# A change to a kernel

A Trainium2 kernel in raw Bass. Each change is traced through the code before it is run; then its result is given, and at the end why.

## The inputs

From the reference program:

~~~python
kernel_name = 'mk_xattn_seq_d1_seqx_r4_17b4b7'
_drawn_inputs = setup_inputs
def setup_inputs(seed: int=0):
    np.random.seed(seed)
    _w = jnp.asarray
    def _rec_inputs():
        import jax
        import jax.numpy as jnp
        _rk = jax.random.key(seed)
        x = -0.000719 + 1.001 * jax.random.normal(jax.random.fold_in(_rk, 1), (8, 512, 320), jnp.float32)
        _lenS = 512 - jax.random.randint(jax.random.fold_in(_rk, 7), (8,), 0, max(1, 512 // 4) + 1, jnp.int32)
        _lenS2 = 512 - jax.random.randint(jax.random.fold_in(_rk, 8), (8,), 0, max(1, 512 // 4) + 1, jnp.int32)
        _ctx_2048P = jax.random.normal(jax.random.fold_in(_rk, 11), (8, 16, 512), jnp.float32)
        _ctx_2048c = jax.random.dirichlet(jax.random.fold_in(_rk, 511), 0.3 * jnp.ones((16,), jnp.float32), (8, 512))
        _ctx_2048t = jnp.einsum('bsk,bkd->bsd', _ctx_2048c, _ctx_2048P)
        _ctx_2048t = _ctx_2048t * jax.lax.rsqrt(jnp.mean(jnp.square(_ctx_2048t)) + 1e-12) * 0.953939
        ctx_2048 = 0.00257118 + 0.99863 * (_ctx_2048t + 0.3 * jax.random.normal(jax.random.fold_in(_rk, 611), (8, 512, 512), jnp.float32))
        fside_S_0 = jax.random.uniform(jax.random.fold_in(_rk, 12), (512,), jnp.float32, 0.0, 0.999706)
        return (x, ctx_2048, fside_S_0)
    x, ctx_2048, fside_S_0 = _rec_inputs()
    def _L0_xattn_setup():
        import jax, jax.numpy as jnp
        import numpy as np
        HEADS = 20
        NUM_TOKENS = 4
        IP_SCALE = 1.0
        SEM_SCALE = 0.5
        RESCALE = 1.0
        EPS = 1e-12
        def _l2norm(x, axis=-1):
            n = jnp.sqrt(jnp.sum(x * x, axis=axis, keepdims=True))
            return x / jnp.maximum(n, EPS)
        key = jax.random.key(seed)
        ks = jax.random.split(key, 10)
        B, S, C = (2, 256, 320)
        T, E = (81, 512)
        inp = {'hidden_states': jax.random.normal(ks[0], (B, S, C), jnp.float32), 'encoder_hidden_states': jax.random.normal(ks[1], (B, T, E), jnp.float32), 'spatial_mask': jax.random.uniform(ks[2], (S,), jnp.float32), 'W_q': jax.random.normal(ks[3], (C, C), jnp.float32) * C ** (-0.5), 'W_k': jax.random.normal(ks[4], (E, C), jnp.float32) * E ** (-0.5), 'W_v': jax.random.normal(ks[5], (E, C), jnp.float32) * E ** (-0.5), 'W_k_ip': jax.random.normal(ks[6], (E, C), jnp.float32) * E ** (-0.5), 'W_v_ip': jax.random.normal(ks[7], (E, C), jnp.float32) * E ** (-0.5), 'W_out': jax.random.normal(ks[8], (C, C), jnp.float32) * C ** (-0.5), 'b_out': jnp.zeros((C,), jnp.float32)}
        return inp
    _L0_xattn_all = _L0_xattn_setup()
    _L0_xattn_in = {k: v for k, v in _L0_xattn_all.items() if k in ('W_q', 'W_k', 'W_v', 'W_k_ip', 'W_v_ip', 'W_out', 'b_out')}
    del _L0_xattn_all
    return {'x': x, 'ctx_2048': ctx_2048, 'fside_S_0': fside_S_0, 'L0_xattn_W_q': _L0_xattn_in['W_q'], 'L0_xattn_W_k': _L0_xattn_in['W_k'], 'L0_xattn_W_v': _L0_xattn_in['W_v'], 'L0_xattn_W_k_ip': _L0_xattn_in['W_k_ip'], 'L0_xattn_W_v_ip': _L0_xattn_in['W_v_ip'], 'L0_xattn_W_out': _L0_xattn_in['W_out'], 'L0_xattn_b_out': _L0_xattn_in['b_out']}
def setup_inputs(seed=0):
    import zlib
    import numpy as np
    out = dict(_drawn_inputs(seed))
    spreads = {'L0_xattn_b_out': (0.0, 0.1)}
    factors = {}
    for name, (base, spread) in spreads.items():
        noise = np.random.default_rng([zlib.crc32(name.encode()), seed]).standard_normal(out[name].shape)
        drawn = base * np.exp(spread * noise) if base else spread * noise
        out[name] = jnp.asarray(drawn.astype(out[name].dtype))
    for name, factor in factors.items():
        out[name] = (out[name] * factor).astype(out[name].dtype)
    return out
~~~

## The kernel

This version passes the check below. Parts that the changes do not touch are left out, as marked.

~~~python
import concourse.bass as bass
from concourse import mybir
from contextlib import ExitStack
def xattn_kernel(
    nc: bass.Bass,
    x: bass.AP,
    ctx: bass.AP,
    spatial_mask: bass.AP,
    w_q: bass.AP,
    w_k: bass.AP,
    w_v: bass.AP,
    w_k_ip: bass.AP,
# ... lines 13 to 16 left out
):
# ... lines 18 to 23 left out
    B, S, C = x.shape
    E = ctx.shape[2]
    N_IP = 4
    T = ctx.shape[1] - N_IP
    H = 20
    D = C // H
# ... lines 30 to 33 left out
    P = 128
    ST = S // P
    TT = 4
    TP = T // TT
    ET = E // P
    CT = [(c, min(P, C - c)) for c in range(0, C, P)]
    NC = len(CT)
    HIP = H * N_IP
    ALLIP = B * N_IP
# ... lines 43 to 47 left out
    U_COLS = [T - TP * k for k in range(TT)]
    GH = [T * k for k in range(TT)]
    UL = [T * TT + sum(U_COLS[:k]) for k in range(TT)]
# ... lines 51 to 53 left out
    HEADS = B * H
    UNITS = HEADS * ST
# ... lines 56 to 63 left out
    with stack:
        def sb(name, shape, dt):
            return stack.enter_context(nc.sbuf_tensor(name, shape, dt))
        def sem(name):
            return stack.enter_context(nc.semaphore(name))
        ident = sb("ident", [P, P], fp32)
        ident16 = sb("ident16", [P, P], fp16)
        ones_row = sb("ones_row", [1, P], fp32)
        headmask = sb("headmask", [P, NC, H], fp32)
        mask_col = sb("mask_col", [P, ST], fp32)
        wq = sb("wq", [P, 2, NC, C], fp16)
        wk = sb("wk", [P, 2, ET, C], fp16)
        wvx = sb("wvx", [P, 2, ET, C + N_IP], fp16)
# ... lines 77 to 82 stand in the diff
        reduced = sb("reduced", [P, HEADS, ST, RCOLS], fp32)
        norms = sb("norms", [P, UNITS], fp32)
        x_sb = sb("x_sb", [P, 2, ST, C], fp32)
        u_sb = sb("u_sb", [TP, 2, U_ALL], fp16)
# ... lines 87 to 98 left out
        work = sb("work", [P, 2 * NC * S], fp32)
        late = sb("late", [P, 2 * NC * 3 * S // 2], fp32)
        parts = late[:, :].bitcast(bf16).rearrange("p (t a s) -> p t a s", t=2 * NC, a=3)
        q_full = work[:, 0:NC * S].rearrange("p (c s) -> p c s", c=NC)
        resid = work[:, NC * S:2 * NC * S].rearrange("p (r s) -> p r s", r=3)
        resid_v = sb("resid_v", [TP, 2, C], fp32)
        sem_raw = sb("sem_raw", [TP, TT, N_IP], fp32)
        sem_res = sb("sem_res", [TP, 2, TT, N_IP], fp32)
# ... lines 107 to 109 left out
        w_sums = sb("w_sums", [P, 3], fp32)
# ... lines 111 to 114 left out
        w_row = sb("w_row", [1, 3], fp32)
# ... lines 116 to 118 left out
        def carve(parts_n, n):
            a = spare[0:parts_n, taken[0]:taken[0] + n]
            taken[0] += n
            assert taken[0] <= HEADS * ST * RCOLS
            return a
        ctx_sb = carve(TP, TT * E).rearrange("p (k e) -> p k e", k=TT)
        ctx_t = carve(P, ET * T).bitcast(fp16).rearrange("p (a e t) -> p a e t", a=2, e=ET)
        x_t = carve(P, NC * S).bitcast(fp16).rearrange("p (a c s) -> p a c s", a=2, c=NC)
        wv_raw = carve(P, ET * C).rearrange("p (e c) -> p e c", e=ET)
# ... lines 128 to 134 stand in the diff
        wq_raw = weight[:, :, :].rearrange("p a t -> p (a t)")[:, 0:NC * C].rearrange("p (m c) -> p m c", m=NC)
        w_squares = [late[:, n * ET * C:(n + 1) * ET * C].rearrange("p (e c) -> p e c", c=C) for n in range(3)]
        ip_squares = late[0:ALLIP, 3 * ET * C:3 * ET * C + E]
        NS, U = 2 * ST * C, H * ST
# ... lines 139 to 144 stand in the diff
        norm_tmp = [over_probs[:, 2 * ST * HIP + n * U:2 * ST * HIP + (n + 1) * U] for n in range(7)]
        ip_stat3 = sb("ip_stat3", [P, 2 * ST * H], fp32)
        ip_probs_t = sb("ip_probs_t", [96, 2, S], fp32)
        over_kip = kip_bd[:, :, :, :].rearrange("p m b c -> p (m b c)")
        y_sb = over_kip[:, 0:ST * C].rearrange("p (s c) -> p s c", s=ST)
        ip_probs = over_kip[:, ST * C:ST * C + 2 * ST * HIP].rearrange("p (a s c) -> p a s c", a=2, s=ST)
        bank = [stack.enter_context(nc.psum_tensor(f"bank{j}", [P, 512], fp32)) for j in range(8)]
        def bank16(j):
            return bank[j][:, :].bitcast(fp16)
        GT_COL = [0, 0, P, 3 * P]
        S_BANK, PT_BANK, Y_BANK, O_BANK = 0, 2, 4, 6
# ... lines 156 to 163 left out
        wout_loaded = sem("wout_loaded")
        w_sums_ready = sem("w_sums_ready")
        w_top_ready = sem("w_top_ready")
        w_root_ready = sem("w_root_ready")
        w_row_ready = sem("w_row_ready")
        w_hi_split = sem("w_hi_split")
        w_split = sem("w_split")
        top_ready = sem("top_ready")
        top_root_ready = sem("top_root_ready")
# ... lines 173 to 178 stand in the diff
        bank_filled = [sem(f"bank_filled{j}") for j in range(8)]
        bank_drained = [sem(f"bank_drained{j}") for j in range(8)]
        x_loaded = sem("x_loaded")
        ctx_loaded = sem("ctx_loaded")
        x_reloaded = [sem(f"x_reloaded{par}") for par in range(2)]
        sumsq_ready = sem("sumsq_ready")
        row_max_ready = sem("row_max_ready")
        scale_row_ready = sem("scale_row_ready")
        q_full_ready = sem("q_full_ready")
        hi_split = sem("hi_split")
        mid_split = sem("mid_split")
        parts_split = sem("parts_split")
# ... lines 191 to 210 left out
        norms_done = sem("norms_done")
        out_filled = sem("out_filled")
        out_drained = sem("out_drained")
# ... lines 214 to 229 left out
        FIRST_USES = [0, 0, 0, 0, 0, 0, 0, 4]
        IP_USES, IP_AFTER = [1, 1, 1, 1, 0, 0, 0, 0], 2
        USES = [3, 3, 3, 3, 3, 3, 3, 4]
        R1 = 3
        RV = 2
# ... lines 235 to 257 stand in the diff
        SPLIT = [(0, 0), (0, 1), (1, 0)]
        IN_TILES = NC + ET
        CONSTS = 13
        def apart(eng):
            eng.sem_inc(unwatched, 1)
        block = stack.enter_context(nc.Block())
        @block.sync
        def _(sp):
# ... lines 266 to 269 left out
            for b in range(B):
                sp.dma_start(ip_rows[b * N_IP:(b + 1) * N_IP, 0, :], ctx[b, T:T + N_IP, :]).then_inc(ip_loaded, 16)
            sp.dma_start(wk_ip, w_k_ip.rearrange("(e p) c -> p e c", p=P)).then_inc(ip_weights_loaded, 16)
            sp.dma_start(wv_ip, w_v_ip.rearrange("(e p) c -> p e c", p=P)).then_inc(ip_weights_loaded, 16)
            def store_batch(b):
                for t in range(2 * NC):
                    c0, cn = CT[t % NC]
                    sp.wait_ge(parts_split, R1 + 2 * NC * b + t + 1)
# ... lines 278 to 285 left out
                sp.wait_ge(bank_drained[GT_JOB[0]], use(GT_JOB, b))
                sp.wait_ge(bank_drained[G_JOB[-1][0]], use(G_JOB[-1], b))
                sp.dma_start(u_parts[b], u_sb[:, 1, :]).then_inc(u_saved, 16)
            def next_batch(b):
                sp.wait_ge(bank_filled[XT_JOB[-1][0]], use(XT_JOB[-1], b))
                sp.dma_start(x_sb[:, 0], x_in[b + 1]).then_inc(x_loaded, 16)
                sp.wait_ge(bank_filled[CT_JOB[-1][0]], use(CT_JOB[-1], b))
                sp.dma_start(ctx_sb, ctx_in[b + 1]).then_inc(ctx_loaded, 16)
                store_batch(b)
            next_batch(0)
            with sp.Fori(1, B - 1) as b:
                next_batch(b)
            def load_u(b, par):
                sp.dma_start(u_sb[:, par, :], u_parts[b]).then_inc(u_loaded, 16)
            def load_heads(b, i, blk, free):
                for r in range(RING):
                    rows = bass.ds(i * (RING * D) + r * D, D)
                    if free:
# ... lines 304 to 342 left out
            sp.wait_ge(bank_filled[XT_JOB[-1][0]], use(XT_JOB[-1], B - 1))
# ... lines 344 to 353 left out
        def _(pool):
            nc.gpsimd.memset(ident[:, :], 0.0).then_inc(consts_made, 1)
            nc.gpsimd.memset(ident16[:, :], 0.0).then_inc(consts_made, 1)
            nc.gpsimd.memset(headmask[:, :, :], 1.0).then_inc(consts_made, 1)
            nc.gpsimd.memset(ones_row[:, :], 1.0).then_inc(consts_made, 1)
# ... lines 359 to 362 left out
            nc.gpsimd.memset(wvx[:, :, :, C:C + N_IP], 0.0).then_inc(consts_made, 1)
# ... lines 364 to 368 left out
            nc.gpsimd.affine_select(out=headmask[:, :, :], in_=headmask[:, :, :], compare_op=ALU.is_ge, fill=0.0,
                                    base=0, pattern=[[P, NC], [-D, H]], channel_multiplier=1).then_inc(consts_made, 1)
            pool.wait_ge(consts_made, 12)
# ... lines 372 to 384 stand in the diff
                    pool.wait_ge(mid_split, 2 * NC * b + t + 1)
                    nc.gpsimd.tensor_tensor(parts[0:cn, t, 2, 0:n], resid[0:cn, t % R1, 0:n], parts[0:cn, t, 1, 0:n],
                                            ALU.subtract).then_inc(parts_split, 1)
                for k in range(TT):
                    j = V_JOB[k]
                    v_k = v_sb[:, :, k, :]
                    r_k = resid_v[:, k % RV, :].rearrange("p (h d) -> p h d", d=D)
                    pool.wait_ge(bank_drained[j[0]], use(j, b))
                    apart(pool)
                    nc.gpsimd.tensor_copy(v_k[:, :, VW_PART:VW_PART + D], r_k).then_inc(v_mid_split, 1)
                    pool.wait_ge(v_mid_split, TT * b + k + 1)
                    nc.gpsimd.tensor_tensor(v_k[:, :, 2 * VW_PART:2 * VW_PART + D], r_k,
                                            v_k[:, :, VW_PART:VW_PART + D], ALU.subtract).then_inc(v_split, 1)
                pool.wait_ge(v_hi_split, TT * (b + 1))
                apart(pool)
                def sem_part(a):
                    return v_sb[:, :, :, a * VW_PART + D:(a + 1) * VW_PART]
                def to_heads(src):
                    return src.unsqueeze(1).broadcast_to([TP, H, TT, N_IP])
                src = sem_raw[:, :, :]
                for a in range(3):
                    nc.gpsimd.tensor_copy(sem_part(a), to_heads(src)).then_inc(sem_step, 1)
                    if a < 2:
                        pool.wait_ge(sem_step, 5 * b + 2 * a + 1)
                        nc.gpsimd.tensor_tensor(sem_res[:, a], src, sem_part(a)[:, 0, :, :],
                                                ALU.subtract).then_inc(sem_step, 1)
# ... lines 411 to 419 stand in the diff
                nc.gpsimd.tensor_tensor(weight[:, st % 2, :], probs[:, st, :], half_hi[:, st % 2, :], ALU.subtract)\
                  .then_inc(weight_ready, 1)
            def reduce_head(g, slot):
                pool.wait_ge(out_drained, 2 + 2 * g + 2)
                apart(pool)
# ... lines 425 to 443 left out
            pool.wait_ge(head_reduced, 2 + HEADS)
            def step(b, par, free):
                if free:
                    pool.wait_ge(text_t_filled, (NC + 1) * (b - 1))
                    apart(pool)
                    apart(pool)
                pool.wait_ge(inv_sum_ready, b + 1)
                apart(pool)
                red_b = reduced[:, bass.ds(b * H, H), :, 0:D]
                inv_b = inv_sum[:, par, :].rearrange("p (h s) -> p h s", s=ST)
                nc.gpsimd.tensor_tensor(text[:, par].rearrange("p s (h d) -> p h s d", d=D), red_b,
                                        inv_b.unsqueeze(3).broadcast_to([P, H, ST, D]), ALU.mult)\
                  .then_inc(text_ready, 1)
# ... lines 457 to 462 left out
        def _(act):
# ... lines 464 to 472 left out
            def scale_root(b):
                act.wait_ge(top_ready, b + 1)
                nc.scalar.activation(top[:, 1, :], top[:, 0, :], ACT.Sqrt, scale=IN_TOP ** -2).then_inc(top_root_ready, 1)
# ... lines 476 to 492 left out
            def batch(b, first, last):
# ... lines 494 to 511 left out
                def middle(t):
                    j, cn = (Q_JOB + K_JOB)[t], CT[t % NC][1]
                    n = S if t < NC else T
                    act.wait_ge(bank_drained[j[0]], use(j, b))
                    nc.scalar.activation(parts[0:cn, t, 1, 0:n], resid[0:cn, t % R1, 0:n], ACT.Copy).then_inc(mid_split, 1)
                act.wait_ge(parts_saved, 1 + 16 * 2 * NC * b)
                for t in range(2 * NC):
                    j, c0, cn = (Q_JOB + K_JOB)[t], *CT[t % NC]
                    act.wait_ge(bank_filled[j[0]], use(j, b))
                    if t < NC:
                        nc.scalar.activation(q_full[0:cn, t, :], bank[j[0]][0:cn, 0:S], ACT.Identity,
                                             scale=scale[0:cn, Q_COL:Q_COL + 1]).then_inc(q_full_ready, 1)
# ... lines 524 to 534 left out
                for k in range(TT):
                    j = V_JOB[k]
                    v_k = v_sb[:, :, k, :]
                    act.wait_ge(bank_filled[j[0]], use(j, b))
                    nc.scalar.activation(v_k[:, :, 0:D], bank[j[0]][0:TP, 0:C].rearrange("p (h d) -> p h d", d=D), ACT.Identity,
                                         scale=scale[0:TP, V_COL:V_COL + 1])
                    nc.scalar.activation(sem_raw[:, k, :], bank[j[0]][0:TP, C:C + N_IP], ACT.Identity,
                                         scale=scale[0:TP, SEM_COL:SEM_COL + 1]).then_inc(v_hi_split, 1)
                    if k == 0:
                        middle(2 * NC - 1)
                act.wait_ge(bank_filled[IPS_JOB[0]], use(IPS_JOB, b))
                apart(act)
# ... lines 547 to 554 stand in the diff
                    act.wait_ge(bank_filled[j[0]], use(j, b))
                    nc.scalar.activation(u_sb[:, 1, GH[k] + k * TP:GH[k] + T], bank[j[0]][0:TP, 0:n], ACT.Copy,
                                         scale=GRAM_SCALE).then_inc(gram_hi_split, 1)
                    if n > TP:
                        if k >= 2:
# ... lines 560 to 574 stand in the diff
            def exp(v, st, free):
                act.wait_ge(row_max_found, v + 1)
                if free:
                    act.wait_ge(norms_done, v - 1)
                nc.scalar.activation(probs[:, st, :], bank[S_BANK + st % 2][:, 0:T], ACT.Exp, bias=neg_max[:, st:st + 1])\
                  .then_inc(probs_ready, 1)
            def halve(v, st):
                act.wait_ge(probs_ready, v + 1)
                act.wait_ge(weight_ready, v + 1)
                nc.scalar.activation(half_hi[:, st % 2, :], probs[:, st, :], ACT.Copy, scale=0.5).then_inc(half_ready, 1)
# ... lines 585 to 588 left out
            def drain_out(g, pair, slot):
                act.wait_ge(out_filled, 2 * g + pair + 1)
                act.wait_ge(head_reduced, g + 1)
                nc.scalar.activation(out_raw[:, 2 * slot + pair].rearrange("p u c -> p (u c)"),
                                     bank[O_BANK + pair][:, 0:2 * VCOLS], ACT.Copy).then_inc(out_drained, 1)
# ... lines 594 to 605 left out
            with act.Fori(1, HEADS // 2) as g2:
                for slot in range(2):
                    head_steps(2 * g2 + slot, slot, False)
            hi(UNITS - 1, (ST - 1) % 2)
            for pair in range(2):
# ... lines 611 to 639 stand in the diff
                dve.wait_ge(sumsq_ready, (TT + ST) * (b + 1))
                nc.vector.tensor_reduce(row_max[0:TP, 0:1], sumsq[0:TP, 0:TT], AX.X, ALU.max)
                nc.vector.tensor_reduce(row_max[:, 1:2], sumsq[:, TT:TT + ST], AX.X, ALU.max).then_inc(row_max_ready, 1)
            def find_top(job, job_b, b):
                dve.wait_ge(bank_filled[job[0]], use(job, job_b))
                nc.vector.tensor_reduce(top[:, 0, :], bank[job[0]][0:1, 0:2 * P].rearrange("p (a t) -> p a t", a=2), AX.X, ALU.max)\
                  .then_inc(bank_drained[job[0]], 1)
                dve.wait_ge(bank_drained[job[0]], use(job, job_b))
                nc.vector.tensor_scalar(top[:, 0, :], top[:, 0, :], TINY, None, ALU.max).then_inc(top_ready, 1)
            def make_scales(b):
# ... lines 650 to 656 left out
                nc.vector.scalar_tensor_tensor(scale_row[:, 6:7], bound[:, 0:1], 2.0 * PROB_SCALE / GRAM_SCALE, bound[:, 0:1],
                                               ALU.mult, ALU.mult).then_inc(scale_row_ready, 1)
            def spread_scales(job, job_b, b):
                dve.wait_ge(bank_filled[job[0]], use(job, job_b))
# ... lines 661 to 663 left out
            nc.vector.memset(wq_raw[CT[-1][1]:P, NC - 1, :], 0.0).then_inc(wq_padded, 1)
# ... lines 665 to 667 left out
            for n, raw, loaded, count in ((2, wq_raw, wq_loaded, 32), (0, wk_raw, wk_loaded, 16), (1, wv_raw, wv_loaded, 16)):
                dve.wait_ge(loaded, count)
                nc.vector.scalar_tensor_tensor(w_squares[n][:, 0:raw.shape[1], :], raw, 1.0, raw, ALU.mult, ALU.mult,
                                               accum_out=w_sums[:, n:n + 1]).then_inc(w_sums_ready, 1)
# ... lines 672 to 675 left out
            nc.vector.tensor_reduce(w_top[:, 0, :], bank[W_TOP[0]][0:1, 0:3 * P].rearrange("p (a t) -> p a t", a=3), AX.X, ALU.max)\
              .then_inc(bank_drained[W_TOP[0]], 1)
            dve.wait_ge(bank_drained[W_TOP[0]], use(W_TOP, 0))
# ... lines 679 to 681 left out
            nc.vector.reciprocal(w_row[:, :], w_top[:, 1, :]).then_inc(w_row_ready, 1)
            nc.vector.tensor_scalar(w_top[:, 2, 0:1], w_top[:, 1, 0:1], SCALE, None, ALU.mult).then_inc(w_row_ready, 1)
            nc.vector.tensor_copy(w_top[:, 2, 1:2], w_top[:, 1, 1:2]).then_inc(w_row_ready, 1)
            dve.wait_ge(w_row_ready, 3)
            make_scales(0)
            dve.wait_ge(bank_filled[W_SCALE[0]], use(W_SCALE, 0))
            nc.vector.tensor_copy(w_scale[:, :], bank[W_SCALE[0]][:, 0:3]).then_inc(bank_drained[W_SCALE[0]], 1)
# ... lines 689 to 694 left out
            def ip_norms():
# ... lines 696 to 703 left out
                nc.vector.tensor_scalar(ip_stat[:, 5:6], ip_stat[:, 4:5], 0.5, EPS, ALU.mult, ALU.max).then_inc(ip_step, 1)
                dve.wait_ge(ip_step, 5)
                nc.vector.reciprocal(ip_stat[:, 6:7], ip_stat[:, 5:6]).then_inc(ip_step, 1)
                dve.wait_ge(ip_step, 6)
                nc.vector.tensor_scalar(ip_rows[:, 1, :], ip_rows[:, 0, :], ip_stat[:, 6:7], None, ALU.mult).then_inc(ip_step, 1)
            def ip_tokens():
# ... lines 710 to 724 stand in the diff
                    dve.wait_ge(in_hi_split, IN_TILES * b + t + 1)
                    if t < NC:
                        cn = CT[t][1]
                        nc.vector.scalar_tensor_tensor(x_t[0:cn, 1, t, :], bank[j[0]][0:cn, 0:S], scale[0:cn, X_COL:X_COL + 1],
                                                       x_t[0:cn, 0, t, :], ALU.mult, ALU.subtract).then_inc(bank_drained[j[0]], 1)
                    else:
                        nc.vector.scalar_tensor_tensor(ctx_t[:, 1, t - NC, :], bank[j[0]][:, 0:T], scale[:, CTX_COL:CTX_COL + 1],
                                                       ctx_t[:, 0, t - NC, :], ALU.mult, ALU.subtract).then_inc(bank_drained[j[0]], 1)
# ... lines 733 to 736 left out
                def residual(t):
                    j, c0, cn = (Q_JOB + K_JOB)[t], *CT[t % NC]
                    n, col = (S, Q_COL) if t < NC else (T, K_COL)
                    dve.wait_ge(hi_split, 2 * NC * b + t + 1)
                    dve.wait_ge(parts_split, 2 * NC * b + t + 1)
# ... lines 742 to 830 left out
            ELEM = 13
            def elem(b, par, free):
                step = ELEM * b
# ... lines 834 to 866 left out
                nc.vector.tensor_tensor(ip_probs[:, par].rearrange("p s (h n) -> p h s n", n=N_IP),
                                        exp3.rearrange("p (h s) n -> p h s n", s=ST),
                                        stat.rearrange("p (h s) -> p h s", s=ST).unsqueeze(3).broadcast_to([P, H, ST, N_IP]),
                                        ALU.mult).then_inc(ip_probs_ready, 1)
# ... lines 871 to 892 left out
        def _(pe):
            pe.wait_ge(consts_made, CONSTS)
            def row(job, cols, n, i):
                return nc.tensor.transpose(bank[job[0]][0:1, i * P:i * P + n], cols[0:n, i:i + 1], ident[0:n, 0:n])
            def tops(job, job_b, b):
                pe.wait_ge(row_max_ready, b + 1)
                row(job, row_max, P, 0)
                row(job, row_max, P, 1).then_inc(bank_filled[job[0]], 1)
            def scales(job, job_b, b):
                pe.wait_ge(bank_drained[job[0]], use(job, job_b) - 1)
# ... lines 903 to 919 stand in the diff
                    last = nc.tensor.transpose(bank[0][:, e * ALLIP:(e + 1) * ALLIP], ip_rows[:, 0, e * P:(e + 1) * P],
                                               ident[0:ALLIP, 0:ALLIP])
                last.then_inc(bank_filled[0], 1)
                pe.wait_ge(ip_step, 7)
                pe.wait_ge(bank_drained[1], ip_use(1) - 1)
                for e in range(ET):
                    last = nc.tensor.transpose(bank[1][:, e * ALLIP:(e + 1) * ALLIP], ip_rows[:, 1, e * P:(e + 1) * P],
                                               ident[0:ALLIP, 0:ALLIP])
                last.then_inc(bank_filled[1], 1)
                pe.wait_ge(ip_weights_loaded, 32)
                pe.wait_ge(bank_drained[0], ip_use(0))
                for j, w in ((2, wk_ip), (3, wv_ip)):
                    pe.wait_ge(bank_drained[j], ip_use(j) - 1)
                    for m, (c0, cn) in enumerate(CT):
                        for e in range(ET):
# ... lines 935 to 949 stand in the diff
                    if not isinstance(count, int) or count > 0:
                        pe.wait_ge(bank_drained[job[0]], count)
                def products(out, terms):
                    n = 0
                    for stationary, moving in terms:
                        for a, m in SPLIT:
                            n += 1
                            last = nc.tensor.matmul(out, stationary(a), moving(m), start=(n == 1), stop=(n == len(SPLIT) * len(terms)))
# ... lines 958 to 961 left out
                for c, (c0, cn) in enumerate(CT):
                    j = XT_JOB[c]
                    for s in range(ST):
                        last = nc.tensor.transpose(bank[j[0]][0:cn, s * P:(s + 1) * P], x_sb[:, 0, s, c0:c0 + cn], ident[:, :])
                    last.then_inc(bank_filled[j[0]], 1)
                pe.wait_ge(ctx_loaded, 16 * (b + 1))
                for e in range(ET):
                    j = CT_JOB[e]
                    free(j)
                    for k in range(TT):
                        last = nc.tensor.transpose(bank[j[0]][:, k * TP:(k + 1) * TP], ctx_sb[:, k, e * P:(e + 1) * P],
# ... lines 973 to 978 stand in the diff
                    pe.wait_ge(bank_drained[XT_JOB[-1][0]], use(XT_JOB[-1], b))
                    free(j)
                    products(bank[j[0]][0:cn, 0:S],
                             [(lambda a, c=c, rn=rn: wq[0:rn, a, c, c0:c0 + cn], lambda a, c=c, rn=rn: x_t[0:rn, a, c, :])
                              for c, (r0, rn) in enumerate(CT)]).then_inc(bank_filled[j[0]], 1)
                if first:
                    pe.wait_ge(w_split, 2)
                pe.wait_ge(bank_drained[CT_JOB[-1][0]], use(CT_JOB[-1], b))
                for m, (c0, cn) in enumerate(CT):
                    j = K_JOB[m]
                    free(j)
                    products(bank[j[0]][0:cn, 0:T],
                             [(lambda a, e=e: wk[:, a, e, c0:c0 + cn], lambda a, e=e: ctx_t[:, a, e, :])
                              for e in range(ET)]).then_inc(bank_filled[j[0]], 1)
                if first:
                    ip_tokens()
                if first:
                    pe.wait_ge(w_split, 3)
                pe.wait_ge(ip_cols_ready, b + 1)
                for k in range(TT):
                    j = V_JOB[k]
                    free(j)
# ... lines 1001 to 1006 stand in the diff
                    products(bank[j[0]][0:TP, 0:U_COLS[k]],
                             [(lambda a, e=e: ctx_t[:, a, e, k * TP:(k + 1) * TP], lambda a, e=e: ctx_t[:, a, e, k * TP:T])
                              for e in range(ET)]).then_inc(bank_filled[j[0]], 1)
                gram(0)
                free(TOP_JOB)
                if last_batch:
# ... lines 1013 to 1028 stand in the diff
                    pe.sem_inc(bank_filled[SCALE_JOB[0]], 1)
                else:
                    scales(SCALE_JOB, b, b + 1)
                gram(2)
                gram(3)
                free(GT_JOB)
                pe.wait_ge(gram_hi_split, TT * b + TT - 1)
                for k in range(1, TT):
                    for i in range(k):
                        last = nc.tensor.transpose(bank16(GT_JOB[0])[0:TP, GT_COL[k] + i * P:GT_COL[k] + i * P + TP],
# ... lines 1039 to 1045 stand in the diff
            for j in range(8):
                pe.wait_ge(bank_drained[j], end_of_phase1(j))
            def scores(r, st, blk, u, free):
                if st == 0:
                    pe.wait_ge(head_loaded[r], 16 * 10 * (blk + 1))
                if free:
# ... lines 1052 to 1054 left out
            def transposes(st, u):
                pe.wait_ge(probs_ready, u + 1)
                for k in range(TT):
                    last = nc.tensor.transpose(bank[PT_BANK + st % 2][0:TP, k * P:(k + 1) * P],
                                               probs[:, st, k * TP:(k + 1) * TP], ident[:, :])
                last.then_inc(probs_t_filled, 1)
            def unit(j, u, blk, par, ahead):
# ... lines 1062 to 1068 left out
                pe.wait_ge(norms_done, u + 1)
                if st % 2 == 0:
                    pe.wait_ge(out_drained, BLK // 2 * blk + j // 2 + 1)
                for k in range(TT):
# ... lines 1073 to 1075 left out
                    last = nc.tensor.matmul(y[:, k * TP:T], hi_k, u_sb[:, par, UL[k]:UL[k] + U_COLS[k]], start=False,
                                            stop=(k == TT - 1))
                last.then_inc(quad_filled, 1)
                pe.wait_ge(lo_ready, u + 1)
                for k in range(TT):
                    last = nc.tensor.matmul(o, probs_lo[:, st % 2, k * P:(k + 1) * P], v_ring[:, r, k, :], start=False,
                                            stop=(k == TT - 1))
                if st % 2 == 1:
                    last.then_inc(out_filled, 1)
# ... lines 1085 to 1090 left out
            with pe.Fori(0, B // 2 - 1) as pair:
                for par in range(2):
                    pe.wait_ge(u_loaded, 16 * (2 * pair + par + 1))
                    apart(pe)
                    with pe.Fori(0, BLOCKS) as i:
                        heads(BLOCKS * (2 * pair + par) + i, par, False)
            pe.wait_ge(u_loaded, 16 * (B - 1))
            with pe.Fori(0, BLOCKS) as i:
                heads(BLOCKS * (B - 2) + i, 0, False)
            pe.wait_ge(u_loaded, 16 * B)
# ... lines 1101 to 1108 stand in the diff
                    pe.wait_ge(text_t_ready, (NC + 1) * b)
                for c, (c0, cn) in enumerate(CT):
                    for s in range(ST):
                        last = nc.tensor.transpose(bank[c][0:cn, s * P:(s + 1) * P], text[:, par, s, c0:c0 + cn], ident[:, :])
                    last.then_inc(text_t_filled, 1)
                pe.wait_ge(ip_probs_ready, b + 1)
                for s in range(ST):
                    last = nc.tensor.transpose(bank[NC][0:HIP, s * P:(s + 1) * P], ip_probs[:, par, s, :], ident[:, :])
                last.then_inc(text_t_filled, 1)
            def project(b, par, free):
                pe.wait_ge(text_t_ready, (NC + 1) * (b + 1))
                for s in range(ST):
                    if free:
                        pe.wait_ge(y_ready, ST * (b - 1) + s + 1)
                    y = bank[4 + s][:, 0:C]
                    for c, (c0, cn) in enumerate(CT):
                        nc.tensor.matmul(y, text_t[0:cn, par, c, s * P:(s + 1) * P], wout[0:cn, c, :], start=(c == 0), stop=False)
# ... lines 1126 to 1131 stand in the diff
            with pe.Fori(1, B // 2) as pair:
                text_transposes(2 * pair, 0, True)
                project(2 * pair - 1, 1, True)
                text_transposes(2 * pair + 1, 1, True)
                project(2 * pair, 0, True)
# ... lines 1137 to 1154 left out
~~~

## The check

Each version is built for the chip and then run in the instruction-level simulator with its race detector on. The run must end, and the outputs must be finite and agree with the reference within bounds. A version can fail by a data race, a semaphore race, a deadlock, NaN or inf, wrong values, a read of memory that it has not written, or a refusal by the build. The simulator fills memory that was never written with NaN and refuses most reads of bytes that still belong to an earlier tile. The race detector takes semaphore waits and drains, with what follows from them, as order. Queue order serves between TensorE's matmuls and transposes, except in the row-tile case below; on another engine it does not order a compute instruction's write after an earlier compute instruction's read, whatever the distance. It also counts as data races, when nothing orders them, two engines on one PSUM bank and 32-partition quadrant, reads included; two matmuls from different row tiles of one tiling mode into one bank and quadrant; and two Pool instructions in which different Q7 cores both read or both write the same 16 partitions, the cores being counted from each operand's start partition. A wait on an engine's compute instruction covers its earlier compute instructions. Most reads of SBUF or PSUM bytes last written under another tensor's name are refused, padding included.

## Change 1, to the kernel above

~~~diff
--- before.py
+++ after.py
@@ -77,6 +77,7 @@
         wout = sb("wout", [P, NC, C], fp32)
         kip_bd = sb("kip_bd", [P, NC, B, HIP], fp32)
         ip_scores = sb("ip_scores", [P, B, H, ST, N_IP], fp32)
+        vip = sb("vip", [P, NC, ALLIP], fp32)
         vw = sb("vw", [96, B, C], fp32)
         scale = sb("scale", [P, 6], fp32)
         norm_scale = sb("norm_scale", [P, B], fp32)
@@ -128,7 +129,7 @@
         ipn_t = carve(P, ET * ALLIP).bitcast(fp16).rearrange("p (a e i) -> p a e i", a=2, e=ET)
         wk_ip = carve(P, ET * C).rearrange("p (e c) -> p e c", e=ET)
         wv_ip = carve(P, ET * C).rearrange("p (e c) -> p e c", e=ET)
-        vip_bd = carve(P, NC * B * HIP).rearrange("p (m b c) -> p m b c", m=NC, b=B)
+        kip_batch = carve(P, NC * HIP).rearrange("p (m c) -> p m c", m=NC)
         ip_rows = carve(ALLIP, 2 * E).rearrange("p (a e) -> p a e", a=2)
         ip_t = carve(P, ET * ALLIP).rearrange("p (e i) -> p e i", e=ET)
         wk_raw = probs[:, :, :].rearrange("p s t -> p (s t)")[:, 0:ET * C].rearrange("p (e c) -> p e c", e=ET)
@@ -139,6 +140,7 @@
         text = late[:, 0:NS].rearrange("p (a s c) -> p a s c", a=2, s=ST)
         square, root = (late[:, NS + n * UNITS:NS + (n + 1) * UNITS] for n in range(2))
         inv_sum = late[:, NS + 2 * UNITS:NS + 2 * UNITS + 2 * U].rearrange("p (a u) -> p a u", a=2)
+        vip_bd = work[:, 0:NC * B * HIP].rearrange("p (m b c) -> p m b c", m=NC, b=B)
         text_t = work[:, :].rearrange("p (a c s) -> p a c s", a=2, c=NC)
         over_probs = probs[:, :, :].rearrange("p s t -> p (s t)")
         fused, ip_exp = (over_probs[:, n * ST * HIP:(n + 1) * ST * HIP] for n in range(2))
@@ -173,6 +175,10 @@
         in_hi_split = sem("in_hi_split")
         ipn_hi_split = sem("ipn_hi_split")
         ip_cols_ready = sem("ip_cols_ready")
+        kip_ready = sem("kip_ready")
+        vip_bd_ready = sem("vip_bd_ready")
+        vw_filled = sem("vw_filled")
+        vw_ready = sem("vw_ready")
         late_loaded = sem("late_loaded")
         ip_step = sem("ip_step")
         ip_root = sem("ip_root")
@@ -235,23 +241,21 @@
         Q_JOB = [(0, 2), (1, 2), (2, 2)]
         XT_JOB = [(0, 1), (1, 1), (2, 1)]
         CT_JOB = [(3, 1), (4, 1), (5, 1), (6, 1)]
-        TOP_JOB, SCALE_JOB = (7, 1), (7, 3)
+        TOP_JOB, SCALE_JOB = (7, 2), (7, 3)
         W_TOP, TOP_0, W_SCALE, SCALE_0 = (7, -3), (7, -2), (7, -1), (7, 0)
         K_JOB = [(3, 2), (4, 2), (5, 2)]
         V_JOB = [(6, 2), (2, 3), (0, 3), (1, 3)]
-        IPS_JOB = (7, 2)
+        IPS_JOB = (7, 1)
         G_JOB, GT_JOB = [(4, 3), (5, 3), (6, 3), (7, 4)], (3, 3)
         def use(job, b):
             j, n = job
             if isinstance(b, int) and b == 0:
                 return FIRST_USES[j] + n + (IP_USES[j] if n > IP_AFTER else 0)
-            return FIRST_USES[j] + IP_USES[j] + 1 + USES[j] * b + n
+            return FIRST_USES[j] + IP_USES[j] + USES[j] * b + n
         def ip_use(j):
             return FIRST_USES[j] + IP_AFTER + 1
-        def vw_use(j):
-            return FIRST_USES[j] + IP_USES[j] + USES[j] + 1
         def end_of_phase1(j):
-            return FIRST_USES[j] + IP_USES[j] + 1 + USES[j] * B
+            return FIRST_USES[j] + IP_USES[j] + USES[j] * B
         CTX_COL, X_COL, K_COL, V_COL, SEM_COL, Q_COL = range(6)
         IN_TOP = 2.0 ** 14
         GRAM_SCALE = GRAM_TOP / IN_TOP ** 2
@@ -372,13 +376,26 @@
             nc.gpsimd.affine_select(out=headmask[:, :, :], in_=headmask[:, :, :], compare_op=ALU.is_ge, fill=0.0,
                                     base=D - 1, pattern=[[-P, NC], [D, H]], channel_multiplier=-1)\
               .then_inc(consts_made, 1)
+            def block_diagonal(bd, src):
+                for m in range(NC):
+                    tokens = src[:, m, :].rearrange("p (b n) -> p b n", b=B)
+                    last = nc.gpsimd.tensor_tensor(
+                        bd[:, m].rearrange("p b (h n) -> p b h n", n=N_IP), tokens.unsqueeze(2).broadcast_to([P, B, H, N_IP]),
+                        headmask[:, m, :].unsqueeze(1).unsqueeze(3).broadcast_to([P, B, H, N_IP]), ALU.mult)
+                return last
             pool.sem_inc(parts_split, R1)
             pool.sem_inc(v_split, RV)
             pool.sem_inc(head_reduced, 2)
             pool.sem_inc(weight_ready, 2)
             for saved in (parts_saved, v_saved, u_saved):
                 pool.sem_inc(saved, 1)
-            def batch(b):
+            def batch(b, first):
+                if first:
+                    pool.wait_ge(bank_drained[2], ip_use(2))
+                else:
+                    pool.wait_ge(bank_filled[IPS_JOB[0]], use(IPS_JOB, b - 1))
+                apart(pool)
+                nc.gpsimd.tensor_copy(kip_batch, kip_bd[:, :, b, :]).then_inc(kip_ready, 1)
                 for t in range(2 * NC):
                     cn = CT[t % NC][1]
                     n = S if t < NC else T
@@ -411,9 +428,12 @@
                         pool.wait_ge(sem_step, 5 * b + 2 * a + 2)
                         apart(pool)
                         src = sem_res[:, a]
-            batch(0)
+            batch(0, True)
             with pool.Fori(1, B) as b:
-                batch(b)
+                batch(b, False)
+            pool.wait_ge(bank_filled[IPS_JOB[0]], use(IPS_JOB, B - 1))
+            pool.wait_ge(parts_split, R1 + 2 * NC * B)
+            block_diagonal(vip_bd, vip).then_inc(vip_bd_ready, 1)
             def weigh(v, st):
                 pool.wait_ge(half_ready, v + 1)
                 pool.wait_ge(norms_done, v + 1)
@@ -547,8 +567,6 @@
                 nc.scalar.activation(ip_scores[:, b].rearrange("p h s n -> p s h n"),
                                      bank[IPS_JOB[0]][:, 0:ST * HIP].rearrange("p (s h n) -> p s h n", s=ST, n=N_IP), ACT.Copy)\
                   .then_inc(bank_drained[IPS_JOB[0]], 1)
-                if not last:
-                    scale_root(b + 1)
                 act.wait_ge(u_saved, 1 + 16 * b)
                 for k in range(TT):
                     j, n = G_JOB[k], U_COLS[k]
@@ -560,15 +578,14 @@
                             act.wait_ge(bank_drained[G_JOB[k - 2][0]], use(G_JOB[k - 2], b))
                         nc.scalar.activation(gram_hi2[:, k % 2, 0:n - TP], bank[j[0]][0:TP, TP:n], ACT.Copy,
                                              scale=2.0 * GRAM_SCALE).then_inc(gram_hi2_split, 1)
+                    if k == 0 and not last:
+                        scale_root(b + 1)
                 act.wait_ge(bank_filled[GT_JOB[0]], use(GT_JOB, b))
                 for k in range(1, TT):
                     src = bank16(GT_JOB[0])[0:TP, GT_COL[k]:GT_COL[k] + k * P].rearrange("p (i t) -> p i t", t=P)[:, :, 0:TP]
                     last_copy = nc.scalar.activation(u_sb[:, 1, GH[k]:GH[k] + k * TP].rearrange("p (i t) -> p i t", t=TP), src, ACT.Copy)
                 last_copy.then_inc(bank_drained[GT_JOB[0]], 1)
             batch(0, True, False)
-            for b in range(B):
-                act.wait_ge(bank_filled[b], vw_use(b))
-                nc.scalar.activation(vw[0:HIP, b, :], bank[b][0:HIP, 0:C], ACT.Copy).then_inc(bank_drained[b], 1)
             with act.Fori(1, B - 1) as b:
                 batch(b, False, False)
             batch(B - 1, False, True)
@@ -611,29 +628,38 @@
                 drain_out(HEADS - 1, pair, 1)
             act.wait_ge(square_ready, 1)
             nc.scalar.activation(root, square, ACT.Sqrt).then_inc(root_ready, 1)
-            def step(b, par):
+            def ip_exps(b):
                 act.wait_ge(ip_fused, b + 1)
                 nc.scalar.activation(ip_exp, fused, ACT.Exp, scale=SEM_SCALE).then_inc(ip_exp_ready, 1)
+            def step(b, par):
                 for c, (c0, cn) in enumerate(CT):
                     act.wait_ge(text_t_filled, (NC + 1) * b + c + 1)
                     nc.scalar.activation(text_t[0:cn, par, c, :], bank[c][0:cn, 0:S], ACT.Copy).then_inc(text_t_ready, 1)
                 act.wait_ge(text_t_filled, (NC + 1) * b + NC + 1)
                 nc.scalar.activation(ip_probs_t[0:HIP, par, :], bank[NC][0:HIP, 0:S], ACT.Copy).then_inc(text_t_ready, 1)
-            with act.Fori(0, B // 2) as pair:
+            ip_exps(0)
+            for b in range(B):
+                act.wait_ge(vw_filled, b + 1)
+                nc.scalar.activation(vw[0:HIP, b, :], bank[b][0:HIP, 0:C], ACT.Copy).then_inc(vw_ready, 1)
+            step(0, 0)
+            ip_exps(1)
+            step(1, 1)
+            with act.Fori(1, B // 2) as pair:
                 for par in range(2):
+                    ip_exps(2 * pair + par)
                     step(2 * pair + par, par)
         @block.vector
         def _(dve):
             dve.sem_inc(norms_done, 2)
             dve.sem_inc(out_drained, 2)
             def squares(b):
-                for k in range(TT + ST):
+                for n_done, k in enumerate([*range(TT, TT + ST), *range(TT)]):
                     if k == 0:
                         dve.wait_ge(ctx_loaded, 16 * (b + 1))
                     if k == TT:
                         dve.wait_ge(x_loaded, 16 * (b + 1))
-                    if k >= 2:
-                        dve.wait_ge(sumsq_ready, (TT + ST) * b + k - 1)
+                    if n_done >= 2:
+                        dve.wait_ge(sumsq_ready, (TT + ST) * b + n_done - 1)
                     a, n, pn = (ctx_sb[:, k, :], E, TP) if k < TT else (x_sb[:, 0, k - TT, :], C, P)
                     nc.vector.scalar_tensor_tensor(discard[0:pn, k % 2, 0:n], a, 1.0, a, ALU.mult, ALU.mult,
                                                    accum_out=sumsq[0:pn, k:k + 1]).then_inc(sumsq_ready, 1)
@@ -710,15 +736,18 @@
                 dve.wait_ge(ipn_hi_split, 1)
                 nc.vector.scalar_tensor_tensor(ipn_t[:, 1], bank[1][:, 0:ET * ALLIP].rearrange("p (e i) -> p e i", e=ET), IN_TOP,
                                                ipn_t[:, 0], ALU.mult, ALU.subtract).then_inc(bank_drained[1], 1)
-                for j, bd in ((2, kip_bd), (3, vip_bd)):
-                    dve.wait_ge(bank_filled[j], ip_use(j))
-                    for m, (c0, cn) in enumerate(CT):
-                        src = bank[j][0:cn, m * ALLIP:(m + 1) * ALLIP].rearrange("p (b n) -> p b n", b=B)
-                        last = nc.vector.tensor_tensor(
-                            bd[0:cn, m].rearrange("p b (h n) -> p b h n", n=N_IP),
-                            src.unsqueeze(2).broadcast_to([cn, B, H, N_IP]),
-                            headmask[0:cn, m, :].unsqueeze(1).unsqueeze(3).broadcast_to([cn, B, H, N_IP]), ALU.mult)
-                    last.then_inc(bank_drained[j], 1)
+                dve.wait_ge(bank_filled[2], ip_use(2))
+                for m, (c0, cn) in enumerate(CT):
+                    src = bank[2][0:cn, m * ALLIP:(m + 1) * ALLIP].rearrange("p (b n) -> p b n", b=B)
+                    last = nc.vector.tensor_tensor(
+                        kip_bd[0:cn, m].rearrange("p b (h n) -> p b h n", n=N_IP),
+                        src.unsqueeze(2).broadcast_to([cn, B, H, N_IP]),
+                        headmask[0:cn, m, :].unsqueeze(1).unsqueeze(3).broadcast_to([cn, B, H, N_IP]), ALU.mult)
+                last.then_inc(bank_drained[2], 1)
+                dve.wait_ge(bank_filled[3], ip_use(3))
+                for m, (c0, cn) in enumerate(CT):
+                    last = nc.vector.tensor_copy(vip[0:cn, m, :], bank[3][0:cn, m * ALLIP:(m + 1) * ALLIP])
+                last.then_inc(bank_drained[3], 1)
             def batch(b, first, last):
                 for t in range(IN_TILES):
                     j = (XT_JOB + CT_JOB)[t]
@@ -903,17 +932,18 @@
                 pe.wait_ge(scale_row_ready, 4 * (b + 1))
                 nc.tensor.matmul(bank[job[0]][:, 0:7], ones_row[:, :], scale_row[:, :], start=True, stop=True)\
                   .then_inc(bank_filled[job[0]], 1)
-            pe.wait_ge(w_sums_ready, 3)
-            for i in range(3):
-                last = row(W_TOP, w_sums, P, i)
-            last.then_inc(bank_filled[W_TOP[0]], 1)
-            pe.wait_ge(bank_drained[W_TOP[0]], use(W_TOP, 0))
-            tops(TOP_0, 0, 0)
-            pe.wait_ge(bank_drained[TOP_0[0]], use(TOP_0, 0))
-            pe.wait_ge(w_row_ready, 1)
-            nc.tensor.matmul(bank[W_SCALE[0]][:, 0:3], ones_row[:, :], w_row[:, :], start=True, stop=True)\
-              .then_inc(bank_filled[W_SCALE[0]], 1)
-            scales(SCALE_0, 0, 0)
+            def first_scales():
+                pe.wait_ge(w_sums_ready, 3)
+                for i in range(3):
+                    last = row(W_TOP, w_sums, P, i)
+                last.then_inc(bank_filled[W_TOP[0]], 1)
+                pe.wait_ge(bank_drained[W_TOP[0]], use(W_TOP, 0))
+                tops(TOP_0, 0, 0)
+                pe.wait_ge(bank_drained[TOP_0[0]], use(TOP_0, 0))
+                pe.wait_ge(w_row_ready, 1)
+                nc.tensor.matmul(bank[W_SCALE[0]][:, 0:3], ones_row[:, :], w_row[:, :], start=True, stop=True)\
+                  .then_inc(bank_filled[W_SCALE[0]], 1)
+                scales(SCALE_0, 0, 0)
             def ip_tokens():
                 pe.wait_ge(bank_drained[0], ip_use(0) - 1)
                 for e in range(ET):
@@ -935,15 +965,6 @@
                             last = nc.tensor.matmul(bank[j][0:cn, m * ALLIP:(m + 1) * ALLIP], w[:, e, c0:c0 + cn], ip_t[:, e, :],
                                                     start=(e == 0), stop=(e == ET - 1))
                     last.then_inc(bank_filled[j], 1)
-            def ip_outputs():
-                pe.wait_ge(wout_loaded, 32)
-                pe.wait_ge(bank_drained[3], ip_use(3))
-                for b in range(B):
-                    pe.wait_ge(bank_drained[b], vw_use(b) - 1)
-                    for c, (r0, rn) in enumerate(CT):
-                        last = nc.tensor.matmul(bank[b][0:HIP, 0:C], vip_bd[0:rn, c, b, :], wout[0:rn, c, :],
-                                                start=(c == 0), stop=(c == NC - 1))
-                    last.then_inc(bank_filled[b], 1)
             def batch(b, first, last_batch):
                 def free(job):
                     count = use(job, b) - 1
@@ -973,6 +994,7 @@
                                                    ident[0:TP, 0:TP])
                     last.then_inc(bank_filled[j[0]], 1)
                 if first:
+                    first_scales()
                     pe.wait_ge(w_split, 1)
                 for m, (c0, cn) in enumerate(CT):
                     j = Q_JOB[m]
@@ -1001,6 +1023,15 @@
                     products(bank[j[0]][0:TP, 0:C + N_IP],
                              [(lambda a, e=e: ctx_t[:, a, e, k * TP:(k + 1) * TP], lambda a, e=e: wvx[:, a, e, :])
                               for e in range(ET)]).then_inc(bank_filled[j[0]], 1)
+                free(IPS_JOB)
+                pe.wait_ge(q_full_ready, NC * (b + 1))
+                pe.wait_ge(kip_ready, b + 1)
+                for s in range(ST):
+                    for c, (r0, rn) in enumerate(CT):
+                        h0, h1 = r0 // D * N_IP, (r0 + rn) // D * N_IP
+                        last = nc.tensor.matmul(bank[IPS_JOB[0]][:, s * HIP + h0:s * HIP + h1], q_full[0:rn, c, s * P:(s + 1) * P],
+                                                kip_batch[0:rn, c, h0:h1], start=True, stop=True)
+                last.then_inc(bank_filled[IPS_JOB[0]], 1)
                 def gram(k):
                     j = G_JOB[k]
                     free(j)
@@ -1013,16 +1044,6 @@
                     pe.sem_inc(bank_filled[TOP_JOB[0]], 1)
                 else:
                     tops(TOP_JOB, b, b + 1)
-                free(IPS_JOB)
-                pe.wait_ge(q_full_ready, NC * (b + 1))
-                if first:
-                    pe.wait_ge(bank_drained[2], ip_use(2))
-                for s in range(ST):
-                    for c, (r0, rn) in enumerate(CT):
-                        h0, h1 = r0 // D * N_IP, (r0 + rn) // D * N_IP
-                        last = nc.tensor.matmul(bank[IPS_JOB[0]][:, s * HIP + h0:s * HIP + h1], q_full[0:rn, c, s * P:(s + 1) * P],
-                                                kip_bd[0:rn, c, b, h0:h1], start=True, stop=True)
-                last.then_inc(bank_filled[IPS_JOB[0]], 1)
                 gram(1)
                 if last_batch:
                     free(SCALE_JOB)
@@ -1039,7 +1060,6 @@
                                                    u_sb[:, 1, GH[i] + k * TP:GH[i] + (k + 1) * TP], ident16[0:TP, 0:TP])
                 last.then_inc(bank_filled[GT_JOB[0]], 1)
             batch(0, True, False)
-            ip_outputs()
             with pe.Fori(1, B - 1) as b:
                 batch(b, False, False)
             batch(B - 1, False, True)
@@ -1101,8 +1121,16 @@
             with pe.Fori(0, BLOCKS - 1) as i:
                 heads(BLOCKS * (B - 1) + i, 1, False)
             heads(BLOCKS * B - 1, 1, True)
-            pe.wait_ge(norms_done, 2 + UNITS)
-            pe.wait_ge(out_drained, 2 + 2 * HEADS)
+            pe.wait_ge(wout_loaded, 32)
+            pe.wait_ge(vip_bd_ready, 1)
+            for b in range(B):
+                if b == Y_BANK:
+                    pe.wait_ge(norms_done, 2 + UNITS)
+                    pe.wait_ge(out_drained, 2 + 2 * HEADS)
+                for c, (r0, rn) in enumerate(CT):
+                    last = nc.tensor.matmul(bank[b][0:HIP, 0:C], vip_bd[0:rn, c, b, :], wout[0:rn, c, :],
+                                            start=(c == 0), stop=(c == NC - 1))
+                last.then_inc(vw_filled, 1)
             def text_transposes(b, par, free):
                 pe.wait_ge(text_ready, b + 1)
                 if free:
@@ -1126,6 +1154,7 @@
                     nc.tensor.matmul(y, ip_probs_t[0:HIP + 1, par, s * P:(s + 1) * P], vw[0:HIP + 1, b, :], start=False,
                                      stop=True).then_inc(y_filled, 1)
             pe.wait_ge(late_loaded, 16 * (1 + B))
+            pe.wait_ge(vw_ready, B)
             text_transposes(0, 0, False)
             text_transposes(1, 1, True)
             project(0, 0, False)
~~~

### Trace

1. The hunks in order.
 - A new SBUF tile `vip` [P, NC, ALLIP].
 - `vip_bd` moves from `spare` to `work`, and `kip_batch` is carved in `spare` (inside `reduced`).
 - Four semaphores are added: `kip_ready`, `vip_bd_ready`, `vw_filled`, `vw_ready`.
 - `TOP_JOB` and `IPS_JOB` swap uses on bank 7; the `+ 1` leaves `use` and `end_of_phase1`.
 - Pool gains `block_diagonal`, a `kip_batch` copy per batch, and the `vip_bd` build after the batches.
 - ScalarE moves `scale_root` and moves the `vw` drain to the tail.
 - VectorE reorders `squares` and copies `vip` out of bank 3.
 - TensorE moves `first_scales`, the IP scores and the `vw` products.

2. Counts for bank use. FIRST_USES + IP_USES for banks 0 to 3 is 1, and the old extra use was `ip_outputs` on every bank b in 0..7. With B = 8 every bank had one, so dropping `+ 1` everywhere matches. For b = 0, bank 7: jobs n = 1, 2, 3, 4 with FIRST_USES 4 give 5, 6, 7, 8. For b = 1: 4 + 0 + 4 + n = 9 to 12. Bank 0 in batch 0: XT n=1 gives 1, Q n=2 gives 2, the IP transpose gives 3, V n=3 gives 4; batch 1 starts at 0 + 1 + 3 + 1 = 5. The counts are contiguous.

3. Bank 7 order on TensorE. W_TOP to SCALE_0 are uses 1 to 4, now issued after the x and ctx transposes of batch 0. Then IPS is 5, TOP 6, SCALE 7, G[3] 8. `free(TOP_JOB)` waits drained 5, which the `ip_scores` copy supplies. In the last batch TOP is a `sem_inc` of filled; its drained increment must come from an unseen VectorE line, which depended on the job constant and so follows the swap.

4. Does moving `first_scales` deadlock? VectorE's `make_scales(0)` and then `batch(0)` need the scales before draining XT banks. The first transposes need only `x_loaded`, `ctx_loaded`, `consts_made`, and free banks 0 to 6 at count zero. They finish before `first_scales`, and TensorE then serves W_TOP. VectorE waits on `bank_filled[W_TOP[0]]`, which comes regardless. Seven distinct banks are used, so no transpose waits on a drain. No cycle.

5. `squares` reorder. The order becomes k = 4, 5, 0, 1, 2, 3 when ST = 2 and TT = 4. The `discard` slot is k % 2: 0, 1, 0, 1, 0, 1. At n_done = 2 the wait is `sumsq_ready` ≥ 6b + 1, covering the first; the slots alternate, so each reuse is covered. The total stays 6, matching `(TT + ST) * (b + 1)`. The x load precedes the ctx load in `next_batch`, so the wait order agrees with the loads.

6. ScalarE `scale_root(b + 1)` now follows gram k = 0 and waits `top_ready`. TOP is on TensorE after `gram(0)` and before `gram(1)`; VectorE's `find_top` needs bank 7 filled to 6. ScalarE's k = 0 step waits only on gram(0), already issued earlier. Does VectorE's drain of G[0] precede or follow `find_top`? That line is left out, but both needed operands come from ScalarE's k = 0 step or earlier, so either order progresses. TensorE's SCALE job then waits `scale_row_ready`, supplied after the root.

7. IP scores now sit between V and gram(0). They wait `q_full_ready` ≥ 3(b + 1), from ScalarE's Q loop, and `kip_ready`. The ScalarE IPS drain comes right after its V loop and before the grams, matching. In batch 0 Pool waits `bank_drained[2]` ≥ `ip_use(2)` = 3, supplied when VectorE drains the K token product, then copies. Does Pool waiting there hold `parts` work that VectorE needs before `ip_tokens`? Pool's `parts[.., 2]` for t = 0 now runs after `ip_tokens` drain of bank 2. `residual(t)` waits `parts_split` ≥ 6b + t + 1, where R1 = 3 is preloaded: t = 0, 1, 2 pass, and t = 3 needs 4, so Pool's first split.

8. So where does VectorE run `ip_tokens()` in batch 0? On TensorE, `ip_tokens` is after the K products. Bank 0 needs `ip_use(0) - 1` = 2 drains, that is Q_JOB[0] drained by `residual(0)`; bank 1 and bank 2 likewise need `residual(1)` and `residual(2)`. Those three pass on preloads. Bank 3 needs `ip_use(3) - 1` = 2 drains: K_JOB[0] = (3, 2), drained by `residual(3)`. TensorE does `for j, w in ((2, wk_ip), (3, wv_ip))`: the j = 2 products are issued and filled before the wait on bank 3. So bank 2's fill needs residuals 0 to 2, and not TensorE's wait on bank 3.

9. VectorE's own order decides the rest. If it runs residuals 0 to 5 before `ip_tokens()`, `residual(3)` waits for Pool's split 0, Pool waits for bank 2's third drain, and that drain is inside VectorE's `ip_tokens()`, a cycle. If it calls `ip_tokens()` after t = NC - 1, then the IP step on bank 3 waits for `ip_use(3)` = 3 fills, which TensorE holds until `bank_drained[3]` reaches 2, that is until `residual(3)`. VectorE sits in `ip_tokens()` and `residual(3)` is later in its queue: also a cycle. The call site is in left-out lines 742 to 830.

10. Is there a split call site that survives? The VectorE `ip_tokens` text shows the bank 2 drain followed directly by `dve.wait_ge(bank_filled[3], ip_use(3))` in one function. That wait needs bank 3 drained twice, CT_JOB[0] and K_JOB[0]. K_JOB[0] = (3, 2) is read by `hi`, q/k `residual` with j = `(Q_JOB + K_JOB)[t]`. ScalarE reads it for the high part, and the residual work reads bank j too, so its drain cannot precede `residual(3)`'s body, which stands after the wait on `parts_split` ≥ 4.

11. Check of that wait: `dve.wait_ge(parts_split, 2 * NC * b + t + 1)` with t = 3, b = 0 asks 4; the preload is `pool.sem_inc(parts_split, R1)` = 3. The fourth increment is Pool's subtraction for t = 0, in `batch(0, True)` after `pool.wait_ge(bank_drained[2], ip_use(2))`. Bank 2 drains in batch 0: XT_JOB[2] is 1, Q_JOB[2] is 2, the token product is 3, V_JOB[1] is 4 with `use` = 3 + 1 = 4. The wait for 3 is truly the token product. Bank 2's fourth use cannot come earlier.

12. Hence both placements close a loop: the bank 2 drain precedes the bank 3 wait, which precedes any return to `residual(3)`, while `residual(3)` needs Pool. In the old code Pool's batch had no such wait, so the residuals ran freely.

13. Remaining places. `vip_bd` over `work`: the build follows the last IPS fill and `parts_split`, so `q_full` and `resid` are finished. Rows 64 to 127 of chunk 2 in `kip_bd` and `vip` reach Pool as full 128-row reads; `vip`'s rows past cn = 64 have no printed writer, and whether a left-out Pool line clears them is not shown. The count CONSTS = 13 is unchanged, and `wait_ge(consts_made, 12)` too, so no new increment was added. That is a later possible fault, reached only after phase 1.

14. Forecast: the hang in batch 0 is met on every schedule, ahead of the `vip` padding read at the end of phase 1. The run is expected to stop with Pool, VectorE and TensorE waiting on one another.

Verdict before the run: it deadlocks (chance of passing: 6 in 100).

### Result

The version failed with a data race.

~~~text
RaceCondition: Single-core race (core 0)
WRITE(x_sb) without proper synchronization with prior op READ(x_sb) which is DVE instruction #2, but this WRITE is only synchronized with DVE instructions through #0. The current op is SDMA packets on HWDGE queue of SP (qSPDynamicHW) engines 0,1,2,3,4,5,6,7,8,9,10,11,12,13,14,15 (#12 on engine 0).
Prior Instruction I-2168 : DVE TensorScalarPtr wait:S[x_loaded]>=16 out=[dt.float32@discard_set:[[1024, 128], [1, 320]], dt.float32@sumsq_set+4:[[8, 128], [1, 1]]] in=[dt.float32@x_sb_set:[[2560, 128], [1, 320]], 1, dt.float32@x_sb_set:[[2560, 128], [1, 320]]] op0=AluOpType.mult reverse0=False op1=AluOpType.mult reverse1=False apply_transpose=False is_tensor_scalar_addr=False is_scalar_tensor_tensor=True is_tensor_tensor_scan=False negate_second_output=False  update:S[sumsq_ready]++1
Current Instruction I-65 :  SP DMACopy wait:S[bank_filled2]>=1 out=[dt.float32@x_sb_set:[[2560, 128], [320, 4], [1, 320]]] in=[dt.float32@in_x_set+163840:[[320, 128], [40960, 4], [1, 320]]] queue=qSPDynamicHW mode=Copy oob_is_err=True cce_op=AluOpType.bypass single_packet=False ant_dge_precooked=True  update:S[x_loaded]+=16
~~~

## Trying a fix

The SDMA write of x_sb waits only for bank_filled2>=1; DVE #2, the first square of `squares(0)`, still reads it. Moving `first_scales()` behind the batch 0 transposes lost the order through row_max_ready; ctx_sb has the same slip. Both reloads must wait for their squares in sumsq_ready: ST, then TT + ST, counts into the batch. In `next_batch` this leaves the moved scales alone.

Two further faults stand behind it. Steps 9 to 12 hold: Pool's early `kip_batch` copy closes the cycle through parts_split 4, so the copy belongs after the parts loop, before IPS needs it. CT gives chunk 2 only 64 rows, and the new `vip` has no writer beyond them, so `block_diagonal` must stop at cn; the `kip_bd` copy likewise.

~~~diff
--- before.py
+++ after.py
@@ -293,6 +293,8 @@
             def next_batch(b):
                 sp.wait_ge(bank_filled[XT_JOB[-1][0]], use(XT_JOB[-1], b))
+                sp.wait_ge(sumsq_ready, (TT + ST) * b + ST)
                 sp.dma_start(x_sb[:, 0], x_in[b + 1]).then_inc(x_loaded, 16)
                 sp.wait_ge(bank_filled[CT_JOB[-1][0]], use(CT_JOB[-1], b))
+                sp.wait_ge(sumsq_ready, (TT + ST) * b + TT + ST)
                 sp.dma_start(ctx_sb, ctx_in[b + 1]).then_inc(ctx_loaded, 16)
                 store_batch(b)
@@ -378,9 +380,9 @@
               .then_inc(consts_made, 1)
             def block_diagonal(bd, src):
-                for m in range(NC):
-                    tokens = src[:, m, :].rearrange("p (b n) -> p b n", b=B)
+                for m, (c0, cn) in enumerate(CT):
+                    tokens = src[0:cn, m, :].rearrange("p (b n) -> p b n", b=B)
                     last = nc.gpsimd.tensor_tensor(
-                        bd[:, m].rearrange("p b (h n) -> p b h n", n=N_IP), tokens.unsqueeze(2).broadcast_to([P, B, H, N_IP]),
-                        headmask[:, m, :].unsqueeze(1).unsqueeze(3).broadcast_to([P, B, H, N_IP]), ALU.mult)
+                        bd[0:cn, m].rearrange("p b (h n) -> p b h n", n=N_IP), tokens.unsqueeze(2).broadcast_to([cn, B, H, N_IP]),
+                        headmask[0:cn, m, :].unsqueeze(1).unsqueeze(3).broadcast_to([cn, B, H, N_IP]), ALU.mult)
                 return last
             pool.sem_inc(parts_split, R1)
@@ -391,10 +393,4 @@
                 pool.sem_inc(saved, 1)
             def batch(b, first):
-                if first:
-                    pool.wait_ge(bank_drained[2], ip_use(2))
-                else:
-                    pool.wait_ge(bank_filled[IPS_JOB[0]], use(IPS_JOB, b - 1))
-                apart(pool)
-                nc.gpsimd.tensor_copy(kip_batch, kip_bd[:, :, b, :]).then_inc(kip_ready, 1)
                 for t in range(2 * NC):
                     cn = CT[t % NC][1]
@@ -403,4 +399,12 @@
                     nc.gpsimd.tensor_tensor(parts[0:cn, t, 2, 0:n], resid[0:cn, t % R1, 0:n], parts[0:cn, t, 1, 0:n],
                                             ALU.subtract).then_inc(parts_split, 1)
+                if first:
+                    pool.wait_ge(bank_drained[2], ip_use(2))
+                else:
+                    pool.wait_ge(bank_filled[IPS_JOB[0]], use(IPS_JOB, b - 1))
+                apart(pool)
+                for m, (c0, cn) in enumerate(CT):
+                    last = nc.gpsimd.tensor_copy(kip_batch[0:cn, m, :], kip_bd[0:cn, m, b, :])
+                last.then_inc(kip_ready, 1)
                 for k in range(TT):
                     j = V_JOB[k]
~~~

Each reload now follows every square of the rows it replaces; those squares never need that reload, so no cycle arises. Pool's parts release `residual(3)` before Pool waits on bank 2, and TensorE needs kip_ready only after all V products. Readers of both diagonals stop at rn, so the shortened writes suffice. The remaining risk is a left-out line that relied on the old scale order or on the former place of `vip_bd`. Chance of passing: 66 in 100.

The patched version passed the check.

The pass confirms the patch as a whole; it was not run on a chip. It cures the race and keeps the moved scales. From batch 1 on the new waits repeat an order that `tops` gives; one wait on `row_max_ready` before `next_batch(0)` would do. "Steps 9 to 12 hold" is too broad: the second placement hangs without Pool, and the cycle rests on a left-out call site. Neither further hunk was tested alone.

## Why change 1 failed

The deciding rule comes from the check: between engines, only waits, drains and what follows from them order accesses. Before the change, TensorE's wait in `tops(TOP_0, 0, 0)` stood ahead of the batch 0 transposes, and VectorE raises what it waits for only after all eight squares.

The Trainium skill's architecture overview says that engines run in parallel, synchronised only by semaphores. So a chip could also overwrite x under a late square and spoil the scale; whether its timing ever does so is not run.

The trace in hindsight. Step 4 is right that the `first_scales` move makes no deadlock, but it stopped there: it never listed what `pe.wait_ge(row_max_ready, b + 1)` had protected. The printed `next_batch`, whose x load waited only on `bank_filled[XT_JOB[-1][0]]`, showed the gap.

Step 5 used ST = 2. The input (8, 512, 320) gives ST = 4, so k runs 4 to 7, then 0 to 3; the total is 8, and the wait at n_done = 2 is `sumsq_ready` ≥ 8b + 1. The `discard` slots still alternate.

The cycle of steps 7 to 12 is not run: the race stopped the version first. It looks likely, but rests on a call site and a drain that are left out, so "on every schedule" in step 14 was too strong. Step 12 also misjudged the second placement of step 9: its loop needs no Pool wait, and the kernel before the change has the same bank 3 wait in `ip_tokens`, so that placement would hang it too and cannot be the real call site. The patched version lacks the cycle, as the `bank_drained[2]` wait now follows the six `parts` splits.

Step 13 was too mild on the padding read: `vip` is new in this change, so no left-out line can clear its padding. The full-row copy from `kip_bd`, whose padding has no printed writer before that copy either, stood in batch 0, not after phase 1. The `0:cn` slices of the patched version avoid both reads.

To carry over. When a change moves a block later on one engine, list each wait in it and find which accesses of other engines or queues relied on that wait through the engine's later semaphore increments. Check the first trip separately, since later trips may keep an equivalent wait.
